# A change to a kernel

A Trainium2 kernel in raw Bass. Each change is traced through the code before it is run; then its result is given, and at the end why.

## The inputs

The reference program's inputs, by name, type and shape:

~~~text
L0_attn_shot_embeddings: float32 [4, 512, 128]
L0_attn_Wd: float32 [2, 128, 32]
L0_attn_bd: float32 [2, 32]
L0_attn_Wi: float32 [2, 128, 32]
L0_attn_bi: float32 [2, 32]
L0_attn_A_log: float32 [2, 32]
L0_attn_Wo: float32 [2, 32, 128]
L0_attn_bo: float32 [2, 128]
L0_attn_Ws: float32 [2, 32, 128]
L0_attn_bs: float32 [2, 128]
L0_attn_gamma: float32 [128]
L0_attn_beta: float32 [128]
L0_ffn_gate_w: float32 [8, 128]
L0_ffn_gate_b: float32 [8]
L0_ffn_w1: float32 [8, 128, 128]
L0_ffn_b1: float32 [8, 128]
L0_ffn_w2: float32 [8, 128, 128]
L0_ffn_b2: float32 [8, 128]
L0_ffn_w3: float32 [8, 128, 128]
L0_ffn_b3: float32 [8, 128]
~~~

## The kernel

This version passes the check below. Parts that the changes do not touch are left out, as marked.

~~~python
from contextlib import ExitStack
import concourse.bass as bass
from concourse import mybir
F32 = mybir.dt.float32
F16 = mybir.dt.float16
ALU = mybir.AluOpType
ACT = mybir.ActivationFunctionType
AX = mybir.AxisListType
P = 128
B, S, D = 4, 512, 128
N = 32
L = 2
E = 8
J = S // P
ITEMS = J * E
EPS = 1e-5
GSTEPS = 18
FAR = -1e30
R_B1, R_B2, R_GW, R_BO, R_BS, R_BD, R_BI, R_A = 0, E, 2 * E, 3 * E, 3 * E + L, 3 * E + 2 * L, 3 * E + 3 * L, 3 * E + 4 * L
ROWS = 3 * E + 5 * L
def program(nc, x_in, Wd, bd, Wi, bi, A_log, Wo, bo, Ws, bs, gate_w, gate_b, w1, b1, w2, b2, w3, b3, out):
    with ExitStack() as ctx:
        def sb(name, shape, dt=F32):
            return ctx.enter_context(nc.sbuf_tensor(name, shape, dt))
        def sem(name):
            return ctx.enter_context(nc.semaphore(name))
        bank = [ctx.enter_context(nc.psum_tensor(f"bank{i}", [P, 512], F32)) for i in range(8)]
        ZD, ZI = bank[0], bank[1]
        XT = bank[2:6]
        RB = bank[2]
        PROJ = bank[2:6]
        MISC = bank[6]
        WCEN, COMP = bank[7], bank[7]
        CROW = bank[6]
        TR2 = [bank[7], bank[6], bank[6], bank[6]]
        GATE, CWT, B3P = bank[7], bank[7], [bank[6], bank[6], bank[6], bank[7]]
        Z1, Z2, Y = bank[0:2], bank[2:4], bank[4:6]
        ident = sb("ident", [P, P])
        centre = sb("centre", [P, P])
        of_batch = sb("of_batch", [P, B])
        of_tile = sb("of_tile", [B * E, B])
        ones = sb("ones", [L, P])
        eps = sb("eps", [P, 1])
        first = sb("first", [P, E])
        rows = sb("rows", [ROWS, P])
        cols = sb("cols", [P, ROWS])
        wdi = sb("wdi", [P, L, 2, N])
        wcen = sb("wcen", [P, 2, N])
        wos0 = sb("wos0", [2 * N, D])
        wosT = sb("wosT", [P, 2, B, N])
        wdi1 = sb("wdi1", [P, 2, B, N])
        bobs = sb("bobs", [L, D])
        bsum0 = sb("bsum0", [P, 1])
        comp = sb("comp", [P, 2, 2, P])
        wos1 = sb("wos1", [P, 2, D])
        wo1 = sb("wo1", [P, B, D])
        ws1 = sb("ws1", [P, B, D])
        const2 = sb("const2", [P, 2])
        bias2 = sb("bias2", [P, 2])
        spa = sb("spa", [P, 4, L])
        nspa = sb("nspa", [P, L])
        gw16 = sb("gw16", [P, 2, E], F16)
        gb = sb("gb", [P, E])
        b3r = sb("b3r", [B * E, D])
# ... lines 65 to 68 left out
        lnv1 = sb("lnv1", [P, B, J])
        rstd1 = sb("rstd1", [P, B, J])
        rexp = sb("rexp", [P, J, B, N])
        rb = sb("rb", [P, S])
        xT = sb("xT", [P, B, S])
        stats2 = sb("stats2", [P, J, B, 6])
        mv = sb("mv", [P, J, B, 2])
        lnv = sb("lnv", [P, J, B])
        rstd = sb("rstd", [P, J, B])
        nmr = sb("nmr", [P, J, B])
        xn = sb("xn", [P, 2, B, D])
        crow = sb("crow", [P, B, D])
        zd = sb("zd", [P, S])
        zi = sb("zi", [P, S])
        absz = sb("absz", [P, S])
        expz = sb("expz", [P, S])
        logz = sb("logz", [P, S])
        posz = sb("posz", [P, S])
        delta = sb("delta", [P, S])
        decay = sb("decay", [P, S])
        drive = sb("drive", [P, S])
        hs = sb("hs", [P, L, S])
        last = sb("last", [P, P])
        wf = sb("wf", [P, 3, E, D])
        wh = sb("wh", [P, 3, E, D], F16)
        wl = sb("wl", [P, 3, E, D], F16)
        xh = sb("xh", [P, J, 512], F16)
# ... lines 96 to 102 left out
        T = J * B
# ... lines 104 to 116 left out
        cwT = sb("cwT", [B * E, J, P])
        x_here = [sem(f"x_here{b}") for b in range(B)]
        w_here = [sem(f"w_here{i}") for i in range(3)]
        rows_here, wdi_here, wos_here, bobs_here, wos1_here, gb_here, b3_here = (
            sem(n) for n in ("rows_here", "wdi_here", "wos_here", "bobs_here", "wos1_here", "gb_here", "b3_here"))
        ident_done, pool_const, centre_done, masks_done, blocks_done = (
            sem(n) for n in ("ident_done", "pool_const", "centre_done", "masks_done", "blocks_done"))
        rowsT_mm, cols_done, wcen_mm, wcen_done, wosT_mm, wosT_done, comp_mm, comp_done = (
            sem(n) for n in ("rowsT_mm", "cols_done", "wcen_mm", "wcen_done", "wosT_mm", "wosT_done", "comp_mm", "comp_done"))
        xT_mm, xT_done, var_done, lnv1_done, rstd1_done, rexp_done, rb_mm, rb_done = (
            sem(n) for n in ("xT_mm", "xT_done", "var_done", "lnv1_done", "rstd1_done", "rexp_done", "rb_mm", "rb_done"))
        a_act, a_done = sem("a_act"), sem("a_done")
        zd_mm, zi_mm, zd_done, zi_done, z_abs, z_exp, z_log, z_pos, z_delta, z_decay, z_drive, scanned = (
            sem(n) for n in ("zd_mm", "zi_mm", "zd_done", "zi_done", "z_abs", "z_exp", "z_log", "z_pos", "z_delta", "z_decay",
                             "z_drive", "scanned"))
        bias_mm, bias_done = sem("bias_mm"), sem("bias_done")
        last_done, crow_mm, crow_read, crow_done, crow_added, proj_mm = (
            sem(n) for n in ("last_done", "crow_mm", "crow_read", "crow_done", "crow_added", "proj_mm"))
        ln_stat, ln_log, ln_rstd, ln_nmr, norm_act, norm_pool, ln_tr, ln_hi, ln_lo = (
            sem(n) for n in ("ln_stat", "ln_log", "ln_rstd", "ln_nmr", "norm_act", "norm_pool", "ln_tr", "ln_hi", "ln_lo"))
        gate_mm, gate_step, gate_exp, cwT_mm, cwT_done, b3_mm, b3_added = (
            sem(n) for n in ("gate_mm", "gate_step", "gate_exp", "cwT_mm", "cwT_done", "b3_mm", "b3_added"))
        wh_done, wl_done = sem("wh_done"), sem("wl_done")
        dve = sem("dve")
        z1_mm, z2_mm, y_mm = sem("z1_mm"), sem("z2_mm"), sem("y_mm")
        r1_done, h1_done, l1_done, r2_done, h2_done = (
            sem(n) for n in ("r1_done", "h1_done", "l1_done", "r2_done", "h2_done"))
        l2_pool, l2_dve, y_used = sem("l2_pool"), sem("l2_dve"), sem("y_used")
        stored = sem("stored")
        block = ctx.enter_context(nc.Block())
        def at(item, plus=1):
            c, k = item
            return c * E + (k + plus)
        def back(c, k, lag):
            return (c, k - lag) if k >= lag else (c - 1, k - lag + E)
        def real(item):
            c, k = item
            return not isinstance(c, int) or 0 <= c * E + k < ITEMS
        def wait(eng, s, value):
            if not isinstance(value, int) or value > 0:
                eng.wait_ge(s, value)
        def wait_l2(eng, item, plus=1):
            c, k = item[0], item[1] + plus - 1
            if k < 0:
                c, k = c - 1, k + E
            if isinstance(c, int) and c < 0:
                return
            wait(eng, l2_pool, c * (E // 2) + (k // 2 + 1))
            wait(eng, l2_dve, c * (E // 2) + ((k + 1) // 2))
        def over_items(eng, step, lag):
            for k in range(E):
                step(0, k)
            with eng.Fori(1, J) as c:
                for k in range(E):
                    step(c, k)
            for k in range(lag):
                step(J, k)
        HALVES = [slice(0, S // 2), slice(S // 2, S)]
        def by_batch(psum):
            return psum[:, :].rearrange("p (b d) -> p b d", b=B)
        @block.sync
        def _(sp):
            for b in range(B):
                sp.dma_start(xt[:, :, b, :], x_in[b].rearrange("(j p) d -> p j d", p=P)).then_inc(x_here[b], 16)
            sp.dma_start(wos0[0:N, :], Wo[0]).then_inc(wos_here, 16)
            sp.dma_start(wos0[N:2 * N, :], Ws[0]).then_inc(wos_here, 16)
            for i, w in enumerate((w1, w2, w3)):
                sp.dma_start(wf[:, i, :, :], w.rearrange("e d o -> d e o")).then_inc(w_here[i], 16)
            for c in range(J):
                sp.wait_ge(y_used, (c + 1) * E)
                sp.dma_start(out[:, c * P:(c + 1) * P, :].rearrange("b p d -> p b d"), xt[:, c, :, :]).then_inc(stored, 16)
            sp.wait_ge(stored, 16 * J)
        @block.gpsimd
        def _(pool):
            pool.memset(ident[:, :], 0.0).then_inc(ident_done, 1)
            pool.wait_ge(ident_done, 1)
            pool.affine_select(out=ident[:, :], in_=ident[:, :], compare_op=ALU.not_equal, fill=1.0, base=0,
                               pattern=[[-1, P]], channel_multiplier=1).then_inc(ident_done, 1)
            for w, v in enumerate((Wo, Ws)):
                pool.dma_start(wos1[:, w, :], v[1].partition_broadcast(B)).then_inc(wos1_here, 16)
            pool.dma_start(b3r[:, :], b3.partition_broadcast(B)).then_inc(b3_here, 16)
            pool.dma_start(gb[:, :], gate_b.partition_broadcast(P)).then_inc(gb_here, 16)
            pool.dma_start(bobs[0:1, :], bo[1:2, :]).then_inc(bobs_here, 16)
            pool.dma_start(bobs[1:2, :], bs[1:2, :]).then_inc(bobs_here, 16)
            pool.wait_ge(masks_done, 2)
            pool.wait_ge(wos1_here, 32)
            for w, to in enumerate((wo1, ws1)):
                pool.tensor_tensor(to[:, :, :], wos1[:, w, :].unsqueeze(1).to_broadcast([P, B, D]),
                                   of_batch[:, :].unsqueeze(2).to_broadcast([P, B, D]), ALU.mult).then_inc(blocks_done, 1)
            pool.wait_ge(b3_here, 16)
            pool.wait_ge(blocks_done, 2)
            pool.tensor_tensor(b3d[:, :, :], b3r[:, :].unsqueeze(1).to_broadcast([B * E, B, D]),
                               of_tile[:, :].unsqueeze(2).to_broadcast([B * E, B, D]), ALU.mult).then_inc(blocks_done, 1)
            for i in range(3):
                pool.wait_ge(wh_done, i + 1)
                pool.tensor_tensor(wl[:, i, :, :], wf[:, i, :, :], wh[:, i, :, :], ALU.subtract).then_inc(wl_done, 1)
            pool.wait_ge(crow_done, 1)
            def add_crow(j):
                pool.tensor_tensor(xt[:, j, :, :], xt[:, j, :, :], crow[:, :, :], ALU.add).then_inc(crow_added, 1)
            def normalise(j):
                pool.wait_ge(ln_nmr, j + 1)
                if j >= 2:
                    pool.wait_ge(ln_tr, j - 1)
                for t in (2, 3):
                    done = pool.tensor_scalar(xn[:, j % 2, t, :], xt[:, j, t, :], rstd[:, j, t:t + 1], nmr[:, j, t:t + 1],
                                              ALU.mult, ALU.add)
                done.then_inc(norm_pool, 1)
            add_crow(1)
            normalise(0)
            add_crow(2)
            add_crow(3)
            normalise(1)
            def step(c, k):
                item = (c, k)
                first_chunk = isinstance(c, int) and c == 0
                if first_chunk and k in (1, 2):
                    normalise(k + 1)
                if real(item):
                    pool.wait_ge(r1_done, at(item))
                    pool.wait_ge(h1_done, at(item))
                    wait(pool, z2_mm, at(item, -3))
                    pool.tensor_tensor(l1[:, k % 4, :], r1[:, k % 4, :], h1[:, k % 4, :], ALU.subtract).then_inc(l1_done, 1)
                item = back(c, k, 2)
                if real(item) and item[1] % 2 == 0:
                    q = item[1] % 4
                    pool.wait_ge(h2_done, at(item))
                    wait(pool, y_mm, at(item, -3))
                    pool.tensor_tensor(l2[:, q, :], r2[:, q, :], h2[:, q, :], ALU.subtract).then_inc(l2_pool, 1)
            over_items(pool, step, 2)
        @block.scalar
        def _(act):
            act.dma_start(wdi[:, :, 0, :], Wd.rearrange("l d n -> d l n")).then_inc(wdi_here, 16)
            act.dma_start(wdi[:, :, 1, :], Wi.rearrange("l d n -> d l n")).then_inc(wdi_here, 16)
            for r, v in ((R_BD, bd), (R_BI, bi), (R_A, A_log)):
                act.dma_start(rows[r:r + L, :].rearrange("l (b n) -> l b n", b=B),
                              v.unsqueeze(1).to_broadcast([L, B, N])).then_inc(rows_here, 16)
            for r, v in ((R_B1, b1), (R_B2, b2), (R_GW, gate_w), (R_BO, bo), (R_BS, bs)):
                act.dma_start(rows[r:r + v.shape[0], :], v).then_inc(rows_here, 16)
            act.preload_act_table_set("natural_log_exp_and_others")
            for b in range(B):
                act.wait_ge(xT_mm, b + 1)
                act.activation(xT[:, b, :], XT[b][:, :], ACT.Copy).then_inc(xT_done, 1)
            act.wait_ge(var_done, 4)
            act.activation(lnv1[:, :, :], var[:, 3, :, :], ACT.Ln, bias=eps[:, :], scale=1.0 / D).then_inc(lnv1_done, 1)
            act.wait_ge(lnv1_done, 1)
            act.activation(rstd1[:, :, :], lnv1[:, :, :], ACT.Exp, scale=-0.5).then_inc(rstd1_done, 1)
            act.wait_ge(cols_done, 1)
            act.activation(spa[:, 0, :], cols[:, R_A:R_A + L], ACT.Abs).then_inc(a_act, 1)
            act.wait_ge(a_act, 1)
            act.activation(spa[:, 1, :], spa[:, 0, :], ACT.Exp, scale=-1.0).then_inc(a_act, 1)
            act.wait_ge(a_act, 2)
            act.activation(spa[:, 2, :], spa[:, 1, :], ACT.Ln, bias=1.0).then_inc(a_act, 1)
            act.wait_ge(rb_mm, 1)
            act.activation(rb[:, :], RB[:, :], ACT.Copy).then_inc(rb_done, 1)
            for l in range(L):
                z, bias_d = (zd, cols[:, R_BD:R_BD + 1]) if l == 0 else (ZD, bias2[:, 0:1])
                if l == 0:
                    act.wait_ge(zd_done, 1)
                else:
                    act.wait_ge(zd_mm, 3)
                    act.wait_ge(bias_done, 1)
                for i, h in enumerate(HALVES):
                    act.activation(absz[:, h], z[:, h], ACT.Abs, bias=bias_d).then_inc(z_abs, 1)
                for i, h in enumerate(HALVES):
                    act.wait_ge(z_abs, 2 * l + i + 1)
                    act.activation(expz[:, h], absz[:, h], ACT.Exp, scale=-1.0).then_inc(z_exp, 1)
                for i, h in enumerate(HALVES):
                    act.wait_ge(z_exp, 2 * l + i + 1)
                    act.activation(logz[:, h], expz[:, h], ACT.Ln, bias=1.0).then_inc(z_log, 1)
                if l == 0:
                    act.wait_ge(a_done, 1)
                for i, h in enumerate(HALVES):
                    act.wait_ge(z_delta, 2 * l + i + 1)
                    act.activation(decay[:, h], delta[:, h], ACT.Exp, scale=nspa[:, l:l + 1]).then_inc(z_decay, 1)
                for i in ((0, 1), (2,))[l]:
                    act.wait_ge(w_here[i], 16)
                    act.activation(wh[:, i, :, :], wf[:, i, :, :], ACT.Copy).then_inc(wh_done, 1)
            act.wait_ge(crow_read, 1)
            act.activation(crow[:, :, :], by_batch(CROW), ACT.Copy).then_inc(crow_done, 1)
            def rstd_of(j):
                act.wait_ge(ln_stat, j + 1)
                act.activation(lnv[:, j, :], mv[:, j, :, 1], ACT.Ln, bias=eps[:, :]).then_inc(ln_log, 1)
                act.wait_ge(ln_log, j + 1)
                act.activation(rstd[:, j, :], lnv[:, j, :], ACT.Exp, scale=-0.5).then_inc(ln_rstd, 1)
            def normalise(j):
                act.wait_ge(ln_nmr, j + 1)
                if j >= 2:
                    act.wait_ge(ln_tr, j - 1)
                for t in (0, 1):
                    done = act.activation(xn[:, j % 2, t, :], xt[:, j, t, :], ACT.Identity, bias=nmr[:, j, t:t + 1],
                                          scale=rstd[:, j, t:t + 1])
                done.then_inc(norm_act, 1)
            def high(j):
                act.wait_ge(ln_tr, j + 1)
                act.activation(xh[:, j, :], TR2[j][:, :], ACT.Copy).then_inc(ln_hi, 1)
            def gate_exps(h):
                tiles = slice(h * T // 2, (h + 1) * T // 2)
                act.wait_ge(gate_step, GSTEPS * h + 3)
                act.activation(ex[:, tiles, :], dl[:, tiles, :], ACT.Exp).then_inc(gate_exp, 1)
            rstd_of(0)
            normalise(0)
# ... lines 318 to 321 left out
            def step(c, k):
                item = (c, k)
                first_chunk = isinstance(c, int) and c == 0
                if real(item):
                    act.wait_ge(z1_mm, at(item))
                    wait(act, l1_done, at(item, -3))
                    bias = cols[:, R_B1 + k:R_B1 + k + 1]
                    act.activation(r1[:, k % 4, :], Z1[k % 2][:, :], ACT.Relu, bias=bias).then_inc(r1_done, 1)
                    wait(act, z2_mm, at(item, -3))
                    act.activation(h1[:, k % 4, :], Z1[k % 2][:, :], ACT.Relu, bias=bias).then_inc(h1_done, 1)
                if first_chunk and k == 0:
                    rstd_of(2)
# ... lines 334 to 338 left out
                if real(item):
                    e = item[1]
                    act.wait_ge(z2_mm, at(item))
                    wait_l2(act, item, -3)
                    act.activation(r2[:, e % 4, :], Z2[e % 2][:, :], ACT.Relu, bias=cols[:, R_B2 + e:R_B2 + e + 1]).then_inc(r2_done, 1)
                if first_chunk and k == 2:
                    normalise(3)
# ... lines 346 to 352 left out
        def _(v):
            steps = [0]
            def then(done):
                steps[0] += 1
                done.then_inc(dve, 1)
                v.wait_ge(dve, steps[0])
# ... lines 359 to 363 left out
            v.wait_ge(ident_done, 2)
            v.tensor_scalar(centre[:, :], ident[:, :], -1.0 / D, None, ALU.add).then_inc(centre_done, 1)
            v.tensor_reduce(of_batch[:, :], ident[:, :].rearrange("p (b n) -> p b n", b=B), AX.X, ALU.add).then_inc(masks_done, 1)
            v.tensor_reduce(of_tile[:, :], ident[0:B * E, 0:B * E].rearrange("p (t e) -> p t e", t=B), AX.X, ALU.add).then_inc(masks_done, 1)
            for b in range(B):
                v.wait_ge(x_here[b], 16)
                for j in range(J):
                    done = v.bn_stats(stats[:, b, j, :], xt[:, j, b, :])
                if b == 1:
                    v.wait_ge(wcen_mm, 1)
                    v.tensor_copy(wcen[:, :, :], WCEN[:, 0:2 * N].rearrange("p (w n) -> p w n", w=2)).then_inc(wcen_done, 1)
            then(done)
            v.tensor_tensor(var[:, 0, :, :], stats[:, :, :, 2], stats[:, :, :, 5], ALU.add).then_inc(var_done, 1)
            v.tensor_tensor(var[:, 1, :, :], stats[:, :, :, 1], stats[:, :, :, 4], ALU.subtract).then_inc(var_done, 1)
            v.wait_ge(var_done, 2)
            v.tensor_tensor(var[:, 2, :, :], var[:, 1, :, :], var[:, 1, :, :], ALU.mult).then_inc(var_done, 1)
            v.wait_ge(var_done, 3)
            v.scalar_tensor_tensor(var[:, 3, :, :], var[:, 2, :, :], D / 4.0, var[:, 0, :, :], ALU.mult, ALU.add).then_inc(var_done, 1)
            v.wait_ge(rowsT_mm, 1)
            v.tensor_copy(cols[:, :], MISC[:, 0:ROWS]).then_inc(cols_done, 1)
            v.wait_ge(rstd1_done, 1)
            v.tensor_copy(rexp[:, :, :, :], rstd1[:, :, :].rearrange("p b j -> p j b").unsqueeze(3).to_broadcast([P, J, B, N])).then_inc(rexp_done, 1)
            v.wait_ge(cols_done, 1)
            v.tensor_tensor(bsum0[:, :], cols[:, R_BO:R_BO + 1], cols[:, R_BS:R_BS + 1], ALU.add)
            v.tensor_copy(wdi1[:, :, :, :], wdi[:, 1, :, :].unsqueeze(2).to_broadcast([P, 2, B, N]))
            v.wait_ge(wosT_mm, 1)
            v.tensor_copy(wosT[:, :, :, :], MISC[:, 64:64 + 2 * N].rearrange("p (w n) -> p w n", w=2).unsqueeze(2).to_broadcast([P, 2, B, N])).then_inc(wosT_done, 1)
            for l in range(L):
                if l == 0:
                    v.wait_ge(rb_done, 1)
                    v.wait_ge(zd_mm, 1)
                    v.tensor_tensor(zd[:, :], ZD[:, :], rb[:, :], ALU.mult).then_inc(zd_done, 1)
                    v.wait_ge(zi_mm, 1)
                    v.tensor_tensor(zi[:, :], ZI[:, :], rb[:, :], ALU.mult).then_inc(zi_done, 1)
                    then(v.tensor_copy(gw16[:, 0, :], cols[:, R_GW:R_GW + E]))
                    v.tensor_tensor(gw16[:, 1, :], cols[:, R_GW:R_GW + E], gw16[:, 0, :], ALU.subtract)
                    v.wait_ge(a_act, 3)
                    then(v.scalar_tensor_tensor(spa[:, 3, :], cols[:, R_A:R_A + L], 0.0, spa[:, 2, :], ALU.max, ALU.add))
                    v.tensor_scalar(nspa[:, :], spa[:, 3, :], -1.0, None, ALU.mult).then_inc(a_done, 1)
                    zd_, zi_, bias_d, bias_i = zd, zi, cols[:, R_BD:R_BD + 1], cols[:, R_BI:R_BI + 1]
                    v.wait_ge(zd_done, 1)
                else:
                    zd_, zi_, bias_d, bias_i = ZD, ZI, bias2[:, 0:1], bias2[:, 1:2]
                    v.wait_ge(z_abs, 4)
                v.tensor_scalar(posz[:, :], zd_[:, :], bias_d, 0.0, ALU.add, ALU.max).then_inc(z_pos, 1)
                if l == 0:
                    v.wait_ge(zi_done, 1)
                else:
                    v.wait_ge(zi_mm, 3)
                v.wait_ge(z_pos, l + 1)
                for i, h in enumerate(HALVES):
                    n = 2 * l + i + 1
                    v.wait_ge(z_log, n)
                    v.tensor_tensor(delta[:, h], posz[:, h], logz[:, h], ALU.add).then_inc(z_delta, 1)
                    v.wait_ge(z_delta, n)
                    v.scalar_tensor_tensor(drive[:, h], zi_[:, h], bias_i, delta[:, h], ALU.add, ALU.mult).then_inc(z_drive, 1)
                for i, h in enumerate(HALVES):
                    n = 2 * l + i + 1
                    v.wait_ge(z_drive, n)
                    v.wait_ge(z_decay, n)
                    if i == 1:
                        v.wait_ge(scanned, n - 1)
                    v.tensor_tensor_scan(hs[:, l, h], decay[:, h], drive[:, h],
                                         0.0 if i == 0 else hs[:, l, h.start - 1:h.start], ALU.mult, ALU.add).then_inc(scanned, 1)
                    if l == 0 and i == 0:
                        v.wait_ge(comp_mm, 1)
                        for w in range(2):
                            v.tensor_tensor(comp[:, w, :, :].rearrange("p k (b n) -> p k b n", b=B),
                                            COMP[:, w * 2 * P:(w + 1) * 2 * P].rearrange("p (k b n) -> p k b n", k=2, b=B),
                                            of_batch[:, :].unsqueeze(1).unsqueeze(3).to_broadcast([P, 2, B, N]), ALU.mult)
                        v.tensor_tensor(const2[:, :], MISC[:, 128:130], cols[:, R_BD + 1:R_BI + 2:L], ALU.add).then_inc(comp_done, 1)
                if l == 0:
                    v.wait_ge(comp_done, 1)
                    v.wait_ge(bias_mm, 1)
                    v.tensor_tensor(bias2[:, :], MISC[:, 132:134], const2[:, :], ALU.add).then_inc(bias_done, 1)
            v.wait_ge(scanned, 2 * L)
            v.tensor_copy(last[:, :], hs[:, 1, S - 1:S].to_broadcast([P, P])).then_inc(last_done, 1)
            def add_proj(j):
                if j >= 1:
                    v.wait_ge(crow_added, j)
                v.wait_ge(proj_mm, j + 1)
                then(v.tensor_tensor(xt[:, j, :, :], xt[:, j, :, :], by_batch(PROJ[j]), ALU.add))
            def statistics(j):
                for t in range(B):
                    done = v.bn_stats(stats2[:, j, t, :], xt[:, j, t, :])
                then(done)
                for t in range(B):
                    done = v.bn_aggr(mv[:, j, t, :], stats2[:, j, t, :])
                done.then_inc(ln_stat, 1)
            def shift(j):
                v.wait_ge(ln_rstd, j + 1)
                v.wait_ge(ln_stat, j + 1)
                v.scalar_tensor_tensor(nmr[:, j, :], mv[:, j, :, 0], -1.0, rstd[:, j, :], ALU.mult, ALU.mult).then_inc(ln_nmr, 1)
            def low(j):
                v.wait_ge(ln_hi, j + 1)
                v.tensor_tensor(xl[:, j, :], TR2[j][:, :], xh[:, j, :], ALU.subtract).then_inc(ln_lo, 1)
            def gate(h, *which):
                tiles = slice(h * T // 2, (h + 1) * T // 2)
                wide = [P, T // 2, E]
                def over_e(t):
                    return t[:, tiles].unsqueeze(2).to_broadcast(wide)
                firsts = first[:, :].unsqueeze(1).to_broadcast(wide)
                for n in which:
                    if n == 0:
                        v.wait_ge(gate_mm, h + 1)
                        done = v.tensor_tensor(lg[:, tiles, :], GATE[:, 0:T // 2 * E].rearrange("p (t e) -> p t e", e=E),
                                               gb[:, :].unsqueeze(1).to_broadcast(wide), ALU.add)
                        done.then_inc(gate_step, 1)
                        continue
# ... lines 473 to 509 left out
            v.wait_ge(crow_mm, 1)
            v.tensor_tensor(xt[:, 0, :, :], xt[:, 0, :, :], by_batch(CROW), ALU.add).then_inc(crow_read, 1)
            v.wait_ge(crow_read, 1)
            statistics(0)
# ... lines 514 to 532 left out
            def cwT_copy(h):
                v.wait_ge(cwT_mm, h + 1)
                v.tensor_copy(cwT[:, 2 * h:2 * h + 2, :], CWT[0:B * E, 256:512].rearrange("p (j q) -> p j q", j=2)).then_inc(cwT_done, 1)
            def add_b3(j):
                v.wait_ge(b3_mm, j + 1)
                if j == 0:
                    v.wait_ge(y_used, 1)
                v.tensor_tensor(xt[:, j, :, :], xt[:, j, :, :], by_batch(B3P[j]), ALU.add).then_inc(b3_added, 1)
            def step(c, k):
                item = (c, k)
# ... lines 543 to 545 left out
                if real(item):
# ... lines 547 to 554 left out
                    if k % 2 == 1:
                        v.wait_ge(h2_done, at(item))
                        v.tensor_tensor(l2[:, q, :], r2[:, q, :], h2[:, q, :], ALU.subtract).then_inc(l2_dve, 1)
                if first_chunk and k == 0:
                    low(3)
                if first_chunk and 2 <= k <= 4:
                    gate(1, *((3, 4, 5), (10, 11, 12), (16, 17))[k - 2])
                if first_chunk and k in (4, 5):
                    add_b3(2 * k - 7)
                item = back(c, k, 2)
                if real(item):
# ... lines 566 to 568 left out
                    for t in range(B):
                        y = xt[:, chunk, t, :]
                        done = v.scalar_tensor_tensor(y, Y[e % 2][:, t * D:(t + 1) * D], cw[:, chunk * B + t, e:e + 1], y, ALU.mult, ALU.add)
                    done.then_inc(y_used, 1)
                if first_chunk and k == 5:
                    v.wait_ge(b3_added, J)
            over_items(v, step, 2)
        @block.tensor
        def _(pe):
            pe.wait_ge(ident_done, 2)
            for b in range(B):
                pe.wait_ge(x_here[b], 16)
                for j in range(J):
                    done = pe.transpose(XT[b][:, j * P:(j + 1) * P], xt[:, j, b, :], ident[:, :])
                done.then_inc(xT_mm, 1)
                if b == 0:
                    pe.wait_ge(wdi_here, 32)
                    pe.wait_ge(centre_done, 1)
                    pe.matmul(WCEN[:, 0:2 * N], centre[:, :], wdi[:, 0, :, :], start=True, stop=True).then_inc(wcen_mm, 1)
            pe.wait_ge(rows_here, 16 * 8)
            pe.transpose(MISC[:, 0:ROWS], rows[:, :], ident[0:ROWS, 0:ROWS]).then_inc(rowsT_mm, 1)
            pe.wait_ge(wcen_done, 1)
            pe.wait_ge(xT_done, B)
            for kind, z, s in ((0, ZD, zd_mm), (1, ZI, zi_mm)):
                for b in range(B):
                    done = pe.matmul(z[b * N:(b + 1) * N, :], wcen[:, kind, :], xT[:, b, :], start=True, stop=True)
                done.then_inc(s, 1)
            pe.wait_ge(rexp_done, 1)
            for j in range(J):
                done = pe.transpose(RB[:, j * P:(j + 1) * P], rexp[:, j, :, :], ident[:, :])
            done.then_inc(rb_mm, 1)
            pe.wait_ge(cols_done, 1)
            pe.wait_ge(wos_here, 32)
            pe.transpose(MISC[:, 64:64 + 2 * N], wos0[:, :], ident[0:2 * N, 0:2 * N]).then_inc(wosT_mm, 1)
            pe.wait_ge(wosT_done, 1)
            for w in range(2):
                pe.matmul(COMP[:, w * 2 * P:(w + 1) * 2 * P], wosT[:, w, :, :], wdi1[:, :, :, :], start=True, stop=True)
            for kind in range(2):
                done = pe.matmul(MISC[:, 128 + kind:129 + kind], wdi1[:, kind, :, :], bsum0[:, :], start=True, stop=True)
            done.then_inc(comp_mm, 1)
            pe.wait_ge(zi_done, 1)
            pe.wait_ge(comp_done, 1)
            for i, h in enumerate(HALVES):
                pe.wait_ge(scanned, i + 1)
                if i == 1:
                    for kind in range(2):
                        done = pe.matmul(MISC[:, 132 + kind:133 + kind], comp[:, 1, kind, :], hs[:, 0, S - 1:S], start=True, stop=True)
                    done.then_inc(bias_mm, 1)
                for kind, z, s in ((0, ZD, zd_mm), (1, ZI, zi_mm)):
                    pe.matmul(z[:, h], comp[:, 0, kind, :], hs[:, 0, h], start=True, stop=True).then_inc(s, 1)
            pe.wait_ge(bobs_here, 32)
            pe.wait_ge(blocks_done, 2)
            pe.wait_ge(bias_done, 1)
            for b in range(B):
                pe.matmul(CROW[:, b * D:(b + 1) * D], ones[:, :], bobs[:, :], start=b == 0, stop=False, skip_group_check=True)
            def hidden(j):
                pe.matmul(PROJ[j][:, :], hs[:, 1, j * P:(j + 1) * P], wo1[:, :, :], start=True, stop=True).then_inc(proj_mm, 1)
            pe.wait_ge(scanned, 3)
            hidden(0)
            pe.wait_ge(last_done, 1)
# ... lines 629 to 632 left out
            def transposes(j):
                pe.wait_ge(norm_act, j + 1)
                pe.wait_ge(norm_pool, j + 1)
                if j == 1:
                    pe.wait_ge(crow_done, 1)
                if j >= 2:
                    pe.wait_ge(ln_lo, j)
                for t in range(B):
                    done = pe.transpose(TR2[j][:, t * P:(t + 1) * P], xn[:, j % 2, t, :], ident[:, :])
                done.then_inc(ln_tr, 1)
            def gates(h):
                pe.wait_ge(ln_lo, 2 * h + 2)
                if h == 1:
                    pe.wait_ge(gate_step, 1)
                    pe.wait_ge(cwT_done, 1)
                for n in range(T // 2):
                    j, to, tok = 2 * h + n // B, GATE[:, n * E:(n + 1) * E], slice(n % B * P, (n % B + 1) * P)
                    pe.matmul(to, xh[:, j, tok], gw16[:, 0, :], start=True, stop=False)
                    pe.matmul(to, xl[:, j, tok], gw16[:, 0, :], start=False, stop=False)
                    done = pe.matmul(to, xh[:, j, tok], gw16[:, 1, :], start=False, stop=True)
                done.then_inc(gate_mm, 1)
            def weights_transposed(h):
                pe.wait_ge(gate_step, GSTEPS * (h + 1))
                for n in range(2):
                    j = 2 * h + n
                    done = pe.transpose(CWT[0:B * E, 256 + n * P:256 + (n + 1) * P], cw[:, j * B:(j + 1) * B, :], ident[:, :])
                done.then_inc(cwT_mm, 1)
            def b3_term(j):
                pe.wait_ge(cwT_done, j // 2 + 1)
                if j == 0:
                    pe.wait_ge(blocks_done, 3)
                    pe.wait_ge(ln_lo, J)
                elif j < 3:
                    pe.wait_ge(b3_added, j)
                pe.matmul(B3P[j][:, :], cwT[:, j, :], b3d[:, :, :], start=True, stop=True).then_inc(b3_mm, 1)
# ... lines 668 to 721 left out
_INS = ["L0_attn_shot_embeddings", "L0_attn_Wd", "L0_attn_bd", "L0_attn_Wi", "L0_attn_bi", "L0_attn_A_log", "L0_attn_Wo",
        "L0_attn_bo", "L0_attn_Ws", "L0_attn_bs", "L0_ffn_gate_w", "L0_ffn_gate_b", "L0_ffn_w1", "L0_ffn_b1", "L0_ffn_w2",
        "L0_ffn_b2", "L0_ffn_w3", "L0_ffn_b3"]
def kernel(**inputs):
# ... lines 726 to 730 left out
    for name in _INS:
        a = _np.ascontiguousarray(inputs[name])
        arrays[f"in_{name}"] = a
        args.append(nc.dram_tensor(f"in_{name}", a.shape, mybir.dt.from_np(a.dtype), kind="ExternalInput").ap())
    args.append(nc.dram_tensor("result", [B, S, D], F32, kind="ExternalOutput").ap())
# ... lines 736 to 739 left out
~~~

## The check

Each version is built for the chip and then run in the instruction-level simulator with its race detector on. The run must end, and the outputs must be finite and agree with the reference within bounds. A version can fail by a data race, a semaphore race, a deadlock, NaN or inf, wrong values, a read of memory that it has not written, or a refusal by the build. The simulator fills memory that was never written with NaN and refuses most reads of bytes that still belong to an earlier tile.

## Change 1, to the kernel above

~~~diff
--- before.py
+++ after.py
@@ -15,6 +15,7 @@
 ITEMS = J * E
 EPS = 1e-5
 GSTEPS = 18
+CAP = 20.0
 FAR = -1e30
 R_B1, R_B2, R_GW, R_BO, R_BS, R_BD, R_BI, R_A = 0, E, 2 * E, 3 * E, 3 * E + L, 3 * E + 2 * L, 3 * E + 3 * L, 3 * E + 4 * L
 ROWS = 3 * E + 5 * L
@@ -26,6 +27,7 @@
             return ctx.enter_context(nc.semaphore(name))
         bank = [ctx.enter_context(nc.psum_tensor(f"bank{i}", [P, 512], F32)) for i in range(8)]
         ZD, ZI = bank[0], bank[1]
+        Z2H = [bank[0:2], bank[2:4]]
         XT = bank[2:6]
         RB = bank[2]
         PROJ = bank[2:6]
@@ -80,10 +82,9 @@
         crow = sb("crow", [P, B, D])
         zd = sb("zd", [P, S])
         zi = sb("zi", [P, S])
-        absz = sb("absz", [P, S])
+        lowz = sb("lowz", [P, S])
         expz = sb("expz", [P, S])
         logz = sb("logz", [P, S])
-        posz = sb("posz", [P, S])
         delta = sb("delta", [P, S])
         decay = sb("decay", [P, S])
         drive = sb("drive", [P, S])
@@ -125,9 +126,9 @@
             sem(n) for n in ("rowsT_mm", "cols_done", "wcen_mm", "wcen_done", "wosT_mm", "wosT_done", "comp_mm", "comp_done"))
         xT_mm, xT_done, var_done, lnv1_done, rstd1_done, rexp_done, rb_mm, rb_done = (
             sem(n) for n in ("xT_mm", "xT_done", "var_done", "lnv1_done", "rstd1_done", "rexp_done", "rb_mm", "rb_done"))
-        a_act, a_done = sem("a_act"), sem("a_done")
-        zd_mm, zi_mm, zd_done, zi_done, z_abs, z_exp, z_log, z_pos, z_delta, z_decay, z_drive, scanned = (
-            sem(n) for n in ("zd_mm", "zi_mm", "zd_done", "zi_done", "z_abs", "z_exp", "z_log", "z_pos", "z_delta", "z_decay",
+        a_low, a_act, a_done = sem("a_low"), sem("a_act"), sem("a_done")
+        zd_mm, zi_mm, zd_done, zi_done, z_low, z_exp, z_log, z_delta, z_decay, z_drive, scanned = (
+            sem(n) for n in ("zd_mm", "zi_mm", "zd_done", "zi_done", "z_low", "z_exp", "z_log", "z_delta", "z_decay",
                              "z_drive", "scanned"))
         bias_mm, bias_done = sem("bias_mm"), sem("bias_done")
         last_done, crow_mm, crow_read, crow_done, crow_added, proj_mm = (
@@ -178,8 +179,11 @@
         def _(sp):
             for b in range(B):
                 sp.dma_start(xt[:, :, b, :], x_in[b].rearrange("(j p) d -> p j d", p=P)).then_inc(x_here[b], 16)
-            sp.dma_start(wos0[0:N, :], Wo[0]).then_inc(wos_here, 16)
-            sp.dma_start(wos0[N:2 * N, :], Ws[0]).then_inc(wos_here, 16)
+            for r, v in ((R_BD, bd), (R_BI, bi), (R_A, A_log)):
+                sp.dma_start(rows[r:r + L, :].rearrange("l (b n) -> l b n", b=B),
+                             v.unsqueeze(1).to_broadcast([L, B, N])).then_inc(rows_here, 16)
+            for r, v in ((R_BO, bo), (R_BS, bs), (R_B1, b1), (R_B2, b2), (R_GW, gate_w)):
+                sp.dma_start(rows[r:r + v.shape[0], :], v).then_inc(rows_here, 16)
             for i, w in enumerate((w1, w2, w3)):
                 sp.dma_start(wf[:, i, :, :], w.rearrange("e d o -> d e o")).then_inc(w_here[i], 16)
             for c in range(J):
@@ -247,11 +251,8 @@
         def _(act):
             act.dma_start(wdi[:, :, 0, :], Wd.rearrange("l d n -> d l n")).then_inc(wdi_here, 16)
             act.dma_start(wdi[:, :, 1, :], Wi.rearrange("l d n -> d l n")).then_inc(wdi_here, 16)
-            for r, v in ((R_BD, bd), (R_BI, bi), (R_A, A_log)):
-                act.dma_start(rows[r:r + L, :].rearrange("l (b n) -> l b n", b=B),
-                              v.unsqueeze(1).to_broadcast([L, B, N])).then_inc(rows_here, 16)
-            for r, v in ((R_B1, b1), (R_B2, b2), (R_GW, gate_w), (R_BO, bo), (R_BS, bs)):
-                act.dma_start(rows[r:r + v.shape[0], :], v).then_inc(rows_here, 16)
+            act.dma_start(wos0[0:N, :], Wo[0]).then_inc(wos_here, 16)
+            act.dma_start(wos0[N:2 * N, :], Ws[0]).then_inc(wos_here, 16)
             act.preload_act_table_set("natural_log_exp_and_others")
             for b in range(B):
                 act.wait_ge(xT_mm, b + 1)
@@ -260,28 +261,18 @@
             act.activation(lnv1[:, :, :], var[:, 3, :, :], ACT.Ln, bias=eps[:, :], scale=1.0 / D).then_inc(lnv1_done, 1)
             act.wait_ge(lnv1_done, 1)
             act.activation(rstd1[:, :, :], lnv1[:, :, :], ACT.Exp, scale=-0.5).then_inc(rstd1_done, 1)
-            act.wait_ge(cols_done, 1)
-            act.activation(spa[:, 0, :], cols[:, R_A:R_A + L], ACT.Abs).then_inc(a_act, 1)
-            act.wait_ge(a_act, 1)
-            act.activation(spa[:, 1, :], spa[:, 0, :], ACT.Exp, scale=-1.0).then_inc(a_act, 1)
-            act.wait_ge(a_act, 2)
-            act.activation(spa[:, 2, :], spa[:, 1, :], ACT.Ln, bias=1.0).then_inc(a_act, 1)
             act.wait_ge(rb_mm, 1)
             act.activation(rb[:, :], RB[:, :], ACT.Copy).then_inc(rb_done, 1)
+            act.wait_ge(a_low, 1)
+            act.activation(spa[:, 1, :], spa[:, 0, :], ACT.Exp).then_inc(a_act, 1)
+            act.wait_ge(a_act, 1)
+            act.activation(spa[:, 2, :], spa[:, 1, :], ACT.Ln, bias=1.0).then_inc(a_act, 1)
             for l in range(L):
-                z, bias_d = (zd, cols[:, R_BD:R_BD + 1]) if l == 0 else (ZD, bias2[:, 0:1])
-                if l == 0:
-                    act.wait_ge(zd_done, 1)
-                else:
-                    act.wait_ge(zd_mm, 3)
-                    act.wait_ge(bias_done, 1)
                 for i, h in enumerate(HALVES):
-                    act.activation(absz[:, h], z[:, h], ACT.Abs, bias=bias_d).then_inc(z_abs, 1)
-                for i, h in enumerate(HALVES):
-                    act.wait_ge(z_abs, 2 * l + i + 1)
-                    act.activation(expz[:, h], absz[:, h], ACT.Exp, scale=-1.0).then_inc(z_exp, 1)
-                for i, h in enumerate(HALVES):
-                    act.wait_ge(z_exp, 2 * l + i + 1)
+                    n = 2 * l + i + 1
+                    act.wait_ge(z_low, n)
+                    act.activation(expz[:, h], lowz[:, h], ACT.Exp).then_inc(z_exp, 1)
+                    act.wait_ge(z_exp, n)
                     act.activation(logz[:, h], expz[:, h], ACT.Ln, bias=1.0).then_inc(z_log, 1)
                 if l == 0:
                     act.wait_ge(a_done, 1)
@@ -379,44 +370,57 @@
             v.tensor_tensor(var[:, 2, :, :], var[:, 1, :, :], var[:, 1, :, :], ALU.mult).then_inc(var_done, 1)
             v.wait_ge(var_done, 3)
             v.scalar_tensor_tensor(var[:, 3, :, :], var[:, 2, :, :], D / 4.0, var[:, 0, :, :], ALU.mult, ALU.add).then_inc(var_done, 1)
+            v.wait_ge(rstd1_done, 1)
+            v.tensor_copy(rexp[:, :, :, :], rstd1[:, :, :].rearrange("p b j -> p j b").unsqueeze(3).to_broadcast([P, J, B, N])).then_inc(rexp_done, 1)
+            v.tensor_copy(wdi1[:, :, :, :], wdi[:, 1, :, :].unsqueeze(2).to_broadcast([P, 2, B, N]))
             v.wait_ge(rowsT_mm, 1)
             v.tensor_copy(cols[:, :], MISC[:, 0:ROWS]).then_inc(cols_done, 1)
-            v.wait_ge(rstd1_done, 1)
-            v.tensor_copy(rexp[:, :, :, :], rstd1[:, :, :].rearrange("p b j -> p j b").unsqueeze(3).to_broadcast([P, J, B, N])).then_inc(rexp_done, 1)
             v.wait_ge(cols_done, 1)
             v.tensor_tensor(bsum0[:, :], cols[:, R_BO:R_BO + 1], cols[:, R_BS:R_BS + 1], ALU.add)
-            v.tensor_copy(wdi1[:, :, :, :], wdi[:, 1, :, :].unsqueeze(2).to_broadcast([P, 2, B, N]))
             v.wait_ge(wosT_mm, 1)
             v.tensor_copy(wosT[:, :, :, :], MISC[:, 64:64 + 2 * N].rearrange("p (w n) -> p w n", w=2).unsqueeze(2).to_broadcast([P, 2, B, N])).then_inc(wosT_done, 1)
+            v.tensor_scalar(spa[:, 0, :], cols[:, R_A:R_A + L], CAP, None, ALU.min).then_inc(a_low, 1)
+            v.wait_ge(a_act, 2)
+            then(v.tensor_tensor(spa[:, 3, :], cols[:, R_A:R_A + L], spa[:, 2, :], ALU.max))
+            v.tensor_scalar(nspa[:, :], spa[:, 3, :], -1.0, None, ALU.mult).then_inc(a_done, 1)
+            def masked_maps():
+                v.wait_ge(comp_mm, 1)
+                for w in range(2):
+                    v.tensor_tensor(comp[:, w, :, :].rearrange("p k (b n) -> p k b n", b=B),
+                                    COMP[:, w * 2 * P:(w + 1) * 2 * P].rearrange("p (k b n) -> p k b n", k=2, b=B),
+                                    of_batch[:, :].unsqueeze(1).unsqueeze(3).to_broadcast([P, 2, B, N]), ALU.mult)
+                v.tensor_tensor(const2[:, :], MISC[:, 128:130], cols[:, R_BD + 1:R_BI + 2:L], ALU.add).then_inc(comp_done, 1)
             for l in range(L):
                 if l == 0:
                     v.wait_ge(rb_done, 1)
                     v.wait_ge(zd_mm, 1)
-                    v.tensor_tensor(zd[:, :], ZD[:, :], rb[:, :], ALU.mult).then_inc(zd_done, 1)
+                    for h in HALVES:
+                        v.tensor_tensor(zd[:, h], ZD[:, h], rb[:, h], ALU.mult).then_inc(zd_done, 1)
+                    zs, bias_d, bias_i = [(zd[:, h], zi[:, h]) for h in HALVES], cols[:, R_BD:R_BD + 1], cols[:, R_BI:R_BI + 1]
+                    v.wait_ge(cols_done, 1)
+                else:
+                    zs, bias_d, bias_i = [(Z2H[i][0][:, h], Z2H[i][1][:, h]) for i, h in enumerate(HALVES)], bias2[:, 0:1], bias2[:, 1:2]
+                    v.wait_ge(bias_done, 1)
+                for i, h in enumerate(HALVES):
+                    if l == 0:
+                        v.wait_ge(zd_done, i + 1)
+                    else:
+                        v.wait_ge(zd_mm, i + 2)
+                    v.tensor_scalar(lowz[:, h], zs[i][0], bias_d, CAP, ALU.add, ALU.min).then_inc(z_low, 1)
+                if l == 0:
                     v.wait_ge(zi_mm, 1)
                     v.tensor_tensor(zi[:, :], ZI[:, :], rb[:, :], ALU.mult).then_inc(zi_done, 1)
-                    then(v.tensor_copy(gw16[:, 0, :], cols[:, R_GW:R_GW + E]))
-                    v.tensor_tensor(gw16[:, 1, :], cols[:, R_GW:R_GW + E], gw16[:, 0, :], ALU.subtract)
-                    v.wait_ge(a_act, 3)
-                    then(v.scalar_tensor_tensor(spa[:, 3, :], cols[:, R_A:R_A + L], 0.0, spa[:, 2, :], ALU.max, ALU.add))
-                    v.tensor_scalar(nspa[:, :], spa[:, 3, :], -1.0, None, ALU.mult).then_inc(a_done, 1)
-                    zd_, zi_, bias_d, bias_i = zd, zi, cols[:, R_BD:R_BD + 1], cols[:, R_BI:R_BI + 1]
-                    v.wait_ge(zd_done, 1)
-                else:
-                    zd_, zi_, bias_d, bias_i = ZD, ZI, bias2[:, 0:1], bias2[:, 1:2]
-                    v.wait_ge(z_abs, 4)
-                v.tensor_scalar(posz[:, :], zd_[:, :], bias_d, 0.0, ALU.add, ALU.max).then_inc(z_pos, 1)
-                if l == 0:
                     v.wait_ge(zi_done, 1)
-                else:
-                    v.wait_ge(zi_mm, 3)
-                v.wait_ge(z_pos, l + 1)
                 for i, h in enumerate(HALVES):
                     n = 2 * l + i + 1
                     v.wait_ge(z_log, n)
-                    v.tensor_tensor(delta[:, h], posz[:, h], logz[:, h], ALU.add).then_inc(z_delta, 1)
+                    v.scalar_tensor_tensor(delta[:, h], zs[i][0], bias_d, logz[:, h], ALU.add, ALU.max).then_inc(z_delta, 1)
+                    if l == 1:
+                        v.wait_ge(zi_mm, i + 2)
                     v.wait_ge(z_delta, n)
-                    v.scalar_tensor_tensor(drive[:, h], zi_[:, h], bias_i, delta[:, h], ALU.add, ALU.mult).then_inc(z_drive, 1)
+                    v.scalar_tensor_tensor(drive[:, h], zs[i][1], bias_i, delta[:, h], ALU.add, ALU.mult).then_inc(z_drive, 1)
+                if l == 0:
+                    masked_maps()
                 for i, h in enumerate(HALVES):
                     n = 2 * l + i + 1
                     v.wait_ge(z_drive, n)
@@ -425,14 +429,9 @@
                         v.wait_ge(scanned, n - 1)
                     v.tensor_tensor_scan(hs[:, l, h], decay[:, h], drive[:, h],
                                          0.0 if i == 0 else hs[:, l, h.start - 1:h.start], ALU.mult, ALU.add).then_inc(scanned, 1)
-                    if l == 0 and i == 0:
-                        v.wait_ge(comp_mm, 1)
-                        for w in range(2):
-                            v.tensor_tensor(comp[:, w, :, :].rearrange("p k (b n) -> p k b n", b=B),
-                                            COMP[:, w * 2 * P:(w + 1) * 2 * P].rearrange("p (k b n) -> p k b n", k=2, b=B),
-                                            of_batch[:, :].unsqueeze(1).unsqueeze(3).to_broadcast([P, 2, B, N]), ALU.mult)
-                        v.tensor_tensor(const2[:, :], MISC[:, 128:130], cols[:, R_BD + 1:R_BI + 2:L], ALU.add).then_inc(comp_done, 1)
                 if l == 0:
+                    then(v.tensor_copy(gw16[:, 0, :], cols[:, R_GW:R_GW + E]))
+                    v.tensor_tensor(gw16[:, 1, :], cols[:, R_GW:R_GW + E], gw16[:, 0, :], ALU.subtract)
                     v.wait_ge(comp_done, 1)
                     v.wait_ge(bias_mm, 1)
                     v.tensor_tensor(bias2[:, :], MISC[:, 132:134], const2[:, :], ALU.add).then_inc(bias_done, 1)
@@ -585,18 +584,19 @@
                     pe.wait_ge(wdi_here, 32)
                     pe.wait_ge(centre_done, 1)
                     pe.matmul(WCEN[:, 0:2 * N], centre[:, :], wdi[:, 0, :, :], start=True, stop=True).then_inc(wcen_mm, 1)
-            pe.wait_ge(rows_here, 16 * 8)
-            pe.transpose(MISC[:, 0:ROWS], rows[:, :], ident[0:ROWS, 0:ROWS]).then_inc(rowsT_mm, 1)
             pe.wait_ge(wcen_done, 1)
             pe.wait_ge(xT_done, B)
             for kind, z, s in ((0, ZD, zd_mm), (1, ZI, zi_mm)):
                 for b in range(B):
                     done = pe.matmul(z[b * N:(b + 1) * N, :], wcen[:, kind, :], xT[:, b, :], start=True, stop=True)
                 done.then_inc(s, 1)
-            pe.wait_ge(rexp_done, 1)
-            for j in range(J):
-                done = pe.transpose(RB[:, j * P:(j + 1) * P], rexp[:, j, :, :], ident[:, :])
-            done.then_inc(rb_mm, 1)
+                if kind == 0:
+                    pe.wait_ge(rexp_done, 1)
+                    for j in range(J):
+                        done = pe.transpose(RB[:, j * P:(j + 1) * P], rexp[:, j, :, :], ident[:, :])
+                    done.then_inc(rb_mm, 1)
+            pe.wait_ge(rows_here, 16 * 8)
+            pe.transpose(MISC[:, 0:ROWS], rows[:, :], ident[0:ROWS, 0:ROWS]).then_inc(rowsT_mm, 1)
             pe.wait_ge(cols_done, 1)
             pe.wait_ge(wos_here, 32)
             pe.transpose(MISC[:, 64:64 + 2 * N], wos0[:, :], ident[0:2 * N, 0:2 * N]).then_inc(wosT_mm, 1)
@@ -614,7 +614,7 @@
                     for kind in range(2):
                         done = pe.matmul(MISC[:, 132 + kind:133 + kind], comp[:, 1, kind, :], hs[:, 0, S - 1:S], start=True, stop=True)
                     done.then_inc(bias_mm, 1)
-                for kind, z, s in ((0, ZD, zd_mm), (1, ZI, zi_mm)):
+                for z, kind, s in ((Z2H[i][0], 0, zd_mm), (Z2H[i][1], 1, zi_mm)):
                     pe.matmul(z[:, h], comp[:, 0, kind, :], hs[:, 0, h], start=True, stop=True).then_inc(s, 1)
             pe.wait_ge(bobs_here, 32)
             pe.wait_ge(blocks_done, 2)
~~~

### Trace

1. The diff in order.
- `CAP = 20.0` is a new constant.
- `Z2H = [bank[0:2], bank[2:4]]` names banks 0,1 for half 0 and banks 2,3 for half 1 of the second layer.
- `absz` and `posz` go; `lowz` [P, S] comes. `z_abs` and `z_pos` go; `a_low` and `z_low` come.
- The eight `rows` DMAs move to the sync queue, the two `wos0` DMAs to the scalar queue.
- The scalar engine loses the `cols_done` wait, the Abs steps and the `zd_mm`/`bias_done` waits, and takes Exp and Ln per half.
- The vector engine gets `rexp` and `wdi1` earlier, the `spa` work before the loop, `masked_maps()` before the scans, `zd` in halves, a new `delta` formula and `gw16` after the scans.
- The tensor engine writes `RB` between the `ZD` and `ZI` matmuls and transposes `rows` after them; second-layer matmuls go to `Z2H[i]`.

2. DMA counts. The sync queue issues 3 + 5 = 8 `rows` transfers of 16, total 128, against `pe.wait_ge(rows_here, 16 * 8)`. `wos0` gets 2 × 16 = 32 against `pe.wait_ge(wos_here, 32)`. Each wait asks for the full total, so no partial completion can meet it. The row ranges are the same constants and cover 3E + 5L rows.

3. Does the new order of the preamble deadlock?
- Tensor: `wcen_done`, `xT_done` 4, `ZD`, then `rexp_done`, `RB`, `ZI`, `rows_here`, `rowsT_mm`, `cols_done`, `wosT_mm`, `wosT_done`, `comp_mm`.
- Vector: `rstd1_done`, `rexp`, `wdi1`, `rowsT_mm`, `cols`, `wosT_mm`, `wosT`, `a_low`, wait `a_act` 2.
- Scalar: `var_done` 4, `rstd1_done`, `rb_mm`, `rb_done`, `a_low`, two `a_act` increments.

`rexp` is issued before the vector's wait on `rowsT_mm`, so `RB` can proceed. `a_low` needs only `cols` and `wosT`, neither of which needs the scalar engine past `rstd1`. `a_act` reaches exactly 2. The chain runs forward.

4. Does `wdi1` read `wdi` before it lands? The vector waited `wcen_mm` at b == 1, and the tensor engine issued that matmul after `pe.wait_ge(wdi_here, 32)`. The data is there.

5. Removed scalar wait on `cols_done`: who orders the later reads `cols[:, R_B1 + k...]`? The vector waits `cols_done` and then issues the min that increments `a_low`; the scalar engine waits `a_low` 1. That carries the order. The removed `zd_mm` and `bias_done` waits guarded reads of `ZD` and `bias2` that the scalar engine no longer makes.

6. `RB` in bank 2. `XT[0]` is bank 2, read by the scalar copies; `pe.wait_ge(xT_done, B)` precedes the `RB` transposes. The scalar then reads bank 2 while the tensor engine writes `ZI`, bank 1, and `MISC`, bank 6. The vector reads `ZD`, bank 0. No shared bank at one time.

7. Bank 6 and bank 7. `rows` lands in `MISC[:, 0:ROWS]`; the next write there follows `cols_done`. The columns from 64 are read before `wosT_done`, which precedes the columns from 128. `masked_maps` reads bank 7 and `MISC[:, 128:130]` after `comp_mm`; `comp_done` is on its last instruction, and the tensor engine passes `pe.wait_ge(comp_done, 1)` before it writes bank 6 again. `bias2` reads `MISC[:, 132:134]` after `bias_mm`, and `CROW` waits `bias_done`. Closed.

8. First layer, values. `zd_done` goes 1, 2; `lowz` for i = 0, 1 waits 1, 2. `z_low` reaches 1, 2; the scalar engine waits n = 1, 2, then `z_exp` n, then `z_log` n. The vector waits `z_log` 1, writes `delta`, waits `z_delta` 1, writes `drive`; the same with 2. The scalar then waits `a_done` and `z_delta` 1, 2. The scan waits `z_drive` and `z_decay` n, and `scanned` 1 for the second half. `masked_maps` before the scans needs `comp_mm`, which needs no scan. No cycle.

9. Are banks 0 and 1 free for the second layer? The tensor engine waits `zi_done` 1, on the last first-layer read; the `ZD` reads before it were covered by the waits on `zd_done` 1 and 2. `scanned` 1 then opens half 0.

10. Second layer. Half 0: `zd_mm` becomes 2 and `zi_mm` 2, from banks 0 and 1. Half 1: `scanned` 2, the bias matmuls, then `zd_mm` 3 from bank 2 and `zi_mm` 3 from bank 3. `lowz` waits `zd_mm` 2, then 3; `drive` waits `zi_mm` 2, then 3. Could a vector read of half 0 meet a tensor write to its bank? Half 1 writes banks 2 and 3, so the reads of banks 0 and 1 are apart. The vector reads bank 2 only after `zd_mm` 3, while bank 3 is being written. Bank 2 columns 256:512 are the ones written and the ones read, so no unwritten word is read.

11. The earlier occupant of bank 2, the scalar's `rb` read, precedes `rb_done`, on which the vector waits before `zi_done`. So the half 1 write is ordered after it.

12. Does `hidden(0)`, into `PROJ[0]` = bank 2, overtake the half 1 readers? It waits `scanned` 3. Before that scan the vector issued `lowz` and `delta` for half 1 and waited `z_delta` 4 before the last `drive`. Bank 2 reads are therefore complete. The last `drive` reads bank 3; anything after `pe.wait_ge(last_done, 1)` follows `scanned` 4, whose scan waited `z_drive` 4. Lines 629 to 632 are left out, but they follow that wait.

13. Buffers reused between layers.
- `lowz` is rewritten after `z_log` 2, which follows both Exps.
- `logz` is rewritten after `z_low` 3, past the first `delta` pair.
- `delta` is rewritten after `z_decay` 2 was waited on.
- `decay` is rewritten after `z_delta` 3, itself behind `bias_mm`, which needs `scanned` 2.

Each is ordered.

14. Values. `delta` = max(z + bias, ln(1 + exp(min(z + bias, 20)))). Below 20 the logarithm is at least z; above, z wins to within e^-20. The Exp stays below 4.9e8, so no infinity. The `spa` form does the same for `A_log`, and `nspa` negates it after `then`.

15. Operand rules. `scalar_tensor_tensor` for `delta` has one PSUM input and `logz` in SBUF, within the limit of one PSUM tensor input that the Trainium skill's PSUM page gives for VectorE. `lowz` takes a pointer scalar plus an immediate, both fp32. All outputs are SBUF.

16. `gw16` moves after the first-layer scans. `gates` waits `ln_lo`, which the vector raises much later in its queue; the first half is waited on by `then`. SBUF shrinks by 2 KiB per partition, and the semaphore count is unchanged.

17. Weighing. No fault was found. The riskiest new access is the second-layer half 1 in bank 2, shared with `RB` before and `PROJ[0]` after; it is closed by the `z_delta` 4 wait ahead of the scan that raises `scanned` to 3. The forecast is that the version will pass.

Verdict before the run: it passes the check (chance of passing: 89 in 100).

### Result

The version passed the check.

## Why change 1 passed

A near version deadlocked:

~~~text
DeadlockException: Deadlock detected!
simulate(): machine quiescent with 20 timeline(s) still parked — deadlock:
  core 0 I-1260: parked on SemWait { wait: SyncWait { sync_type: semaphore, id: 140, ant_name: Some("zi_done"), wait_mode: sem_ge_imm, wait_value: Some(1), wait_reg: None }, receive_overhead_ns: 12 }
  core 0 I-269: parked on SemWait { wait: SyncWait { sync_type: semaphore, id: 141, ant_name: Some("z_low"), wait_mode: sem_ge_imm, wait_value: Some(1), wait_reg: None }, receive_overhead_ns: 8 }
[cut]
~~~

From that version to this one (the hunks that bear on the fault; 6 others are left out):

~~~diff
--- before.py
+++ after.py
@@ -372,19 +371,69 @@
             v.wait_ge(var_done, 3)
             v.scalar_tensor_tensor(var[:, 3, :, :], var[:, 2, :, :], D / 4.0, var[:, 0, :, :], ALU.mult, ALU.add).then_inc(var_done, 1)
+            v.wait_ge(rstd1_done, 1)
+            v.tensor_copy(rexp[:, :, :, :], rstd1[:, :, :].rearrange("p b j -> p j b").unsqueeze(3).to_broadcast([P, J, B, N])).then_inc(rexp_done, 1)
+            v.tensor_copy(wdi1[:, :, :, :], wdi[:, 1, :, :].unsqueeze(2).to_broadcast([P, 2, B, N]))
             v.wait_ge(rowsT_mm, 1)
             v.tensor_copy(cols[:, :], MISC[:, 0:ROWS]).then_inc(cols_done, 1)
-            v.wait_ge(rstd1_done, 1)
-            v.tensor_copy(rexp[:, :, :, :], rstd1[:, :, :].rearrange("p b j -> p j b").unsqueeze(3).to_broadcast([P, J, B, N])).then_inc(rexp_done, 1)
             v.wait_ge(cols_done, 1)
             v.tensor_tensor(bsum0[:, :], cols[:, R_BO:R_BO + 1], cols[:, R_BS:R_BS + 1], ALU.add)
-            v.tensor_copy(wdi1[:, :, :, :], wdi[:, 1, :, :].unsqueeze(2).to_broadcast([P, 2, B, N]))
             v.wait_ge(wosT_mm, 1)
             v.tensor_copy(wosT[:, :, :, :], MISC[:, 64:64 + 2 * N].rearrange("p (w n) -> p w n", w=2).unsqueeze(2).to_broadcast([P, 2, B, N])).then_inc(wosT_done, 1)
-            v.wait_ge(comp_mm, 1)
-            for w in range(2):
-                v.tensor_tensor(comp[:, w, :, :].rearrange("p k (b n) -> p k b n", b=B),
-                                COMP[:, w * 2 * P:(w + 1) * 2 * P].rearrange("p (k b n) -> p k b n", k=2, b=B),
-                                of_batch[:, :].unsqueeze(1).unsqueeze(3).to_broadcast([P, 2, B, N]), ALU.mult)
-            v.tensor_tensor(const2[:, :], MISC[:, 128:130], cols[:, R_BD + 1:R_BI + 2:L], ALU.add).then_inc(comp_done, 1)
+            v.tensor_scalar(spa[:, 0, :], cols[:, R_A:R_A + L], CAP, None, ALU.min).then_inc(a_low, 1)
+            v.wait_ge(a_act, 2)
+            then(v.tensor_tensor(spa[:, 3, :], cols[:, R_A:R_A + L], spa[:, 2, :], ALU.max))
+            v.tensor_scalar(nspa[:, :], spa[:, 3, :], -1.0, None, ALU.mult).then_inc(a_done, 1)
+            def masked_maps():
+                v.wait_ge(comp_mm, 1)
+                for w in range(2):
+                    v.tensor_tensor(comp[:, w, :, :].rearrange("p k (b n) -> p k b n", b=B),
+                                    COMP[:, w * 2 * P:(w + 1) * 2 * P].rearrange("p (k b n) -> p k b n", k=2, b=B),
+                                    of_batch[:, :].unsqueeze(1).unsqueeze(3).to_broadcast([P, 2, B, N]), ALU.mult)
+                v.tensor_tensor(const2[:, :], MISC[:, 128:130], cols[:, R_BD + 1:R_BI + 2:L], ALU.add).then_inc(comp_done, 1)
+            for l in range(L):
+                if l == 0:
+                    v.wait_ge(rb_done, 1)
+                    v.wait_ge(zd_mm, 1)
+                    for h in HALVES:
+                        v.tensor_tensor(zd[:, h], ZD[:, h], rb[:, h], ALU.mult).then_inc(zd_done, 1)
+                    zs, bias_d, bias_i = [(zd[:, h], zi[:, h]) for h in HALVES], cols[:, R_BD:R_BD + 1], cols[:, R_BI:R_BI + 1]
+                    v.wait_ge(cols_done, 1)
+                else:
+                    zs, bias_d, bias_i = [(Z2H[i][0][:, h], Z2H[i][1][:, h]) for i, h in enumerate(HALVES)], bias2[:, 0:1], bias2[:, 1:2]
+                    v.wait_ge(bias_done, 1)
+                for i, h in enumerate(HALVES):
+                    if l == 0:
+                        v.wait_ge(zd_done, i + 1)
+                    else:
+                        v.wait_ge(zd_mm, i + 2)
+                    v.tensor_scalar(lowz[:, h], zs[i][0], bias_d, CAP, ALU.add, ALU.min).then_inc(z_low, 1)
+                if l == 0:
+                    v.wait_ge(zi_mm, 1)
+                    v.tensor_tensor(zi[:, :], ZI[:, :], rb[:, :], ALU.mult).then_inc(zi_done, 1)
+                    v.wait_ge(zi_done, 1)
+                for i, h in enumerate(HALVES):
+                    n = 2 * l + i + 1
+                    v.wait_ge(z_log, n)
+                    v.scalar_tensor_tensor(delta[:, h], zs[i][0], bias_d, logz[:, h], ALU.add, ALU.max).then_inc(z_delta, 1)
+                    if l == 1:
+                        v.wait_ge(zi_mm, i + 2)
+                    v.wait_ge(z_delta, n)
+                    v.scalar_tensor_tensor(drive[:, h], zs[i][1], bias_i, delta[:, h], ALU.add, ALU.mult).then_inc(z_drive, 1)
+                if l == 0:
+                    masked_maps()
+                for i, h in enumerate(HALVES):
+                    n = 2 * l + i + 1
+                    v.wait_ge(z_drive, n)
+                    v.wait_ge(z_decay, n)
+                    if i == 1:
+                        v.wait_ge(scanned, n - 1)
+                    v.tensor_tensor_scan(hs[:, l, h], decay[:, h], drive[:, h],
+                                         0.0 if i == 0 else hs[:, l, h.start - 1:h.start], ALU.mult, ALU.add).then_inc(scanned, 1)
+                if l == 0:
+                    then(v.tensor_copy(gw16[:, 0, :], cols[:, R_GW:R_GW + E]))
+                    v.tensor_tensor(gw16[:, 1, :], cols[:, R_GW:R_GW + E], gw16[:, 0, :], ALU.subtract)
+                    v.wait_ge(comp_done, 1)
+                    v.wait_ge(bias_mm, 1)
+                    v.tensor_tensor(bias2[:, :], MISC[:, 132:134], const2[:, :], ALU.add).then_inc(bias_done, 1)
             v.wait_ge(scanned, 2 * L)
             v.tensor_copy(last[:, :], hs[:, 1, S - 1:S].to_broadcast([P, P])).then_inc(last_done, 1)
~~~

The change replaces the scalar engine's Abs steps by a min on the vector engine and leaves Exp and Ln on the scalar engine. Two other engines depend on increments from the vector engine's layer loop. The scalar engine stops at `act.wait_ge(z_low, n)`, and the tensor engine at `pe.wait_ge(zi_done, 1)`. `v.tensor_scalar(lowz[:, h], zs[i][0], bias_d, CAP, ALU.add, ALU.min).then_inc(z_low, 1)` and `v.tensor_tensor(zi[:, :], ZI[:, :], rb[:, :], ALU.mult).then_inc(zi_done, 1)` feed them.

The near version lacks that whole vector loop. After `comp_done` its vector engine goes to `v.wait_ge(scanned, 2 * L)`, with no scan left to raise `scanned`. The message shows this: I-1260 parked on `zi_done` at 1, I-269 on `z_low` at 1. Neither semaphore has a producer there. The deciding rule comes from the code: a wait needs an increment that can be reached.

The place easiest to break inside the change is the preamble. The tensor engine now waits `rexp_done` before it transposes `rows`, so the vector engine must issue `rexp` before `v.wait_ge(rowsT_mm, 1)`, and it does. The opposite order would make both wait for ever (not run). The near run does not test this order, since its preamble differs and reached the `zi_done` wait.

On a chip. No chip run of this version is shown, and a pass in the simulator leaves that open.

The trace in hindsight. Step 8 decided it: it follows `z_low` 1, 2 from the vector engine to the scalar waits and finds no cycle. Step 9 uses the `zi_done` increment, and step 3 closes the `rexp_done`/`rowsT_mm` order. The recounts hold: 8 × 16 = 128 for `rows_here`, 2 × 16 = 32 for `wos_here`, `a_act` 2, `zd_mm` and `zi_mm` 1, 2, 3, SBUF down 2 KiB per partition. Step 12 names the left-out lines 629 to 632 but rests on the printed `last_done` wait before them. The pass settles the bank 2 and bank 3 reuse of steps 10 to 12 for the simulator only.

To carry over. When a change moves work to another engine and renames its semaphores, check that each new wait on the other engines has a reachable increment in the moved code. When two engines' preambles are reordered, walk both queues together to see that no two waits, one on each engine, are each for an instruction queued behind the other wait.
